# A change to a kernel

A Trainium2 kernel in raw Bass. Each change is traced through the code before it is run; then its result is given, and at the end why.

## The kernel

This version passes the check below. Parts that the changes do not touch are left out, as marked.

~~~python
# ... lines 1 to 4 stand in the diff
F32 = mybir.dt.float32
F32R = mybir.dt.float32r
ALU = mybir.AluOpType
ACT = mybir.ActivationFunctionType
AX = mybir.AxisListType
P = 128
D = 256
DK = D // P
EPS = 1e-5
BANK = 512
N_KEYS = 12544
TILES = N_KEYS // P
CHUNK_TILES = 4
CHUNK = CHUNK_TILES * P
TAIL_TILES = TILES % CHUNK_TILES
N_FULL = TILES // CHUNK_TILES
X0_HEADS = 16
X0_DK = 64
X0_DV = D // X0_HEADS
# ... lines 24 to 26 left out
A0_HEADS, A0_KV, A0_DH = 16, 4, 16
HID = 1024
# ... lines 29 to 34 stand in the diff
        self.sem, self.n = sem, 0
    def mark(self, inst):
        inst.then_inc(self.sem, 1)
        self.n += 1
        return (self.sem, self.n)
class Link:
    def __init__(self, sem, consumer, step=1):
        self.sem, self.consumer, self.step, self.n = sem, consumer, step, 0
    def sent_by(self, inst):
        inst.then_inc(self.sem, self.step)
    def wait(self):
        self.n += self.step
        self.consumer.wait_ge(self.sem, self.n)
# ... lines 48 to 51 left out
def build(nc, a, out):
    ctx = ExitStack()
    PE, AC, DV, GP, SP = nc.tensor, nc.scalar, nc.vector, nc.gpsimd, nc.sync
    def sb(name, shape, dt=F32, stack=ctx):
        return stack.enter_context(nc.sbuf_tensor(name, [P] + list(shape), dt))
    def sem(name):
        return ctx.enter_context(nc.semaphore(name))
    pe, ac, dv, gp = (Done(sem("s_" + n)) for n in ("pe", "act", "dve", "pool"))
    seen = {}
    def wait(eng, *points):
        for s, v in points:
            key = (id(eng), id(s))
            if seen.get(key, 0) < v:
                eng.wait_ge(s, v)
                seen[key] = v
    n_loads = [0]
    def load(dst, src, eng=SP):
        n_loads[0] += 1
        s = sem(f"s_load{n_loads[0]}")
        eng.dma_start(dst, src).then_inc(s, 16)
        return (s, 16)
    def settle(consumers):
        for eng, links in consumers.items():
# ... lines 75 to 79 left out
    ps = ctx.enter_context(nc.psum_tensor("ps", [P, 8, BANK], F32))
    ident = sb("ident", [P])
# ... lines 82 to 85 left out
    pos = sb("pos", [N_EXPERTS])
    pos99 = sb("pos99", [N_EXPERTS])
# ... lines 88 to 92 left out
    wait(GP, c0)
    GP.affine_select(out=ident[:, :], in_=ident[:, :], compare_op=ALU.not_equal, fill=1.0,
                     base=0, pattern=[[-1, P]], channel_multiplier=1)
    GP.affine_select(out=mask4[:, :], in_=mask4[:, :], compare_op=ALU.is_ge, fill=0.0,
                     base=0, pattern=[[-32, 4]], channel_multiplier=1)
    c1 = gp.mark(GP.affine_select(out=mask2[:, :], in_=mask2[:, :], compare_op=ALU.is_ge, fill=0.0,
                                  base=0, pattern=[[-64, 2]], channel_multiplier=1))
    wait(GP, c1)
    GP.affine_select(out=mask4[:, :], in_=mask4[:, :], compare_op=ALU.is_ge, fill=0.0,
                     base=31, pattern=[[32, 4]], channel_multiplier=-1)
    GP.affine_select(out=mask2[:, :], in_=mask2[:, :], compare_op=ALU.is_ge, fill=0.0,
                     base=63, pattern=[[64, 2]], channel_multiplier=-1)
# ... lines 105 to 110 left out
    xbuf = [sb("x_even", [D]), sb("x_odd", [D])]
    xn = sb("xn", [D])
    xnT = sb("xnT", [DK, P])
# ... lines 114 to 116 left out
    last = {"x": None, "xn_free": []}
# ... lines 118 to 124 stand in the diff
        readers[b] = []
        return b
# ... lines 127 to 130 left out
    def read_by(b, point, n=1):
        for i in range(n):
            readers[b + i].append(point)
    flip = [0]
    def copy_out(dst, src, banks, after, mul=None, eng=None):
        flip[0] += 1
        use_act = flip[0] % 2 if eng is None else eng == "act"
        if use_act:
            wait(AC, *after)
            i = AC.copy(dst, src) if mul is None else AC.mul(dst, src, mul)
            p = ac.mark(i)
        else:
            wait(DV, *after)
            i = (DV.tensor_copy(dst, src) if mul is None
                 else DV.tensor_scalar(dst, src, mul, None, ALU.mult))
            p = dv.mark(i)
        for b in banks:
            read_by(b, p)
        return p
    def matmuls(dst, pairs):
# ... lines 151 to 157 stand in the diff
        for i in range(0, len(blocks), per):
            part = blocks[i:i + per]
            b = next_bank()
            wait(PE, *after)
            for j, blk in enumerate(part):
                t = PE.transpose(ps[:, b, j * P:j * P + rows], blk, ident[0:rows, 0:rows])
# ... lines 164 to 171 stand in the diff
        s0 = dv.mark(DV.bn_stats(stat[:, 0:6], x[:, :]))
        wait(DV, s0)
        s1 = dv.mark(DV.bn_aggr(mv[:, :], stat[:, 0:6]))
        wait(DV, s1)
        s2 = dv.mark(DV.tensor_scalar(mv[:, 1:2], mv[:, 1:2], EPS, None, ALU.add))
        wait(GP, s2)
        s2 = gp.mark(GP.tensor_tensor(rstd[:, :], mv[:, 1:2], minus_half[:, :], ALU.pow))
        wait(DV, s2, *last["xn_free"])
        s3 = dv.mark(DV.tensor_scalar(xn[:, :], x[:, :], mv[:, 0:1], rstd[:, 0:1], ALU.subtract, ALU.mult))
        tp = transposed(lambda i, n: xnT[:, :, :], [xn[:, k * P:(k + 1) * P] for k in range(DK)], [s3])
        last["xn_free"] = tp
        return s3, tp
    def add_to_x(branch, after, banks=()):
        x, y = xbuf[state["x"]], xbuf[1 - state["x"]]
        wait(DV, *after)
        last["x"] = dv.mark(DV.tensor_tensor(y[:, :], x[:, :], branch, ALU.add))
        for b in banks:
            read_by(b, last["x"])
        state["x"] = 1 - state["x"]
# ... lines 191 to 196 stand in the diff
        SP.wait_ge(s, 16)
# ... lines 198 to 203 stand in the diff
        wk_hi, wk_lo = (sb(f"wk_{part}", [DK, X0_HEADS * X0_DK], F32R, st) for part in ("hi", "lo"))
# ... lines 205 to 210 left out
        ctx_free = Link(sem("s_ctx_free"), SP)
# ... lines 212 to 220 stand in the diff
        wk_in, wq_in = (a["L0_xattn_" + n].rearrange("(k p) n -> p k n", p=P) for n in ("wk", "wq"))
# ... lines 222 to 226 left out
        def split(hi, lo, w, cols, ld):
            wait(AC, ld)
            t = ac.mark(AC.copy(hi[:, :, cols], w[:, :, cols]))
            wait(DV, t, ld)
            return dv.mark(DV.tensor_tensor(lo[:, :, cols], w[:, :, cols], hi[:, :, cols], ALU.subtract))
        def queries(half, xnT_ok):
            b = next_bank()
            wait(PE, ld_wq[half], *xnT_ok)
# ... lines 235 to 239 left out
            scale, parts = float(X0_DK) ** -0.5, []
# ... lines 241 to 247 left out
            for rows, src, hs in parts:
                for dst in (top, low):
                    t = dv.mark(DV.scalar_tensor_tensor(out=q_lo[dst, hs, :], in0=src, scalar=scale,
# ... lines 251 to 262 stand in the diff
        dm = sb("dm", [X0_HEADS], stack=st)
# ... lines 264 to 269 stand in the diff
        init = gp.mark(GP.memset(vals[1][:, :, :, X0_DV:PADV], 1.0))
# ... lines 271 to 281 left out
        piece_from_dve = Link(sem("l_piece_from_dve"), PE)
# ... lines 283 to 285 left out
        out_kept = Link(sem("l_out_kept"), PE)
        alpha_ok = Link(sem("l_alpha_ok"), DV)
        self_dv = Link(sem("l_self_dv"), DV)
        S = lambda i: ps[:, 2 * i:2 * i + 2, :]
        T0, T1, K, O = (ps[:, b, :] for b in (4, 5, 6, 7))
        consumers = {
            PE: [to_turn, kept0, kept1, piece_from_act, piece_from_dve, k_kept, out_kept] + sem_ctx,
# ... lines 293 to 296 left out
        def k_products(slot, p, nt, K=K, free=False, wait_kept=True):
# ... lines 298 to 307 left out
        def k_high(p, nt, K=K):
# ... lines 309 to 312 left out
        def k_low(p, nt, K=K):
# ... lines 314 to 362 left out
        def exps(slot, p, nt):
            to_exp.wait()
            for j in range(2):
                i = AC.activation(probs[p % 2][:, j, 0:nt * P], S(p % 2)[:, j, 0:nt * P], ACT.Exp,
                                  bias=negm[slot][:, 2 * p + j:2 * p + j + 1], scale=1.0)
            to_turn.sent_by(i)
            if p == PAIRS - 1:
                alpha_ok.sent_by(AC.activation(alpha[:, :], dm[:, :], ACT.Exp))
# ... lines 371 to 398 left out
        def out_piece():
            for q in range(QUADS):
                m = PE.transpose(T0[:, q * P:(q + 1) * P], outT[:, q, :], ident[:, :])
            piece_to_dve.sent_by(m)
        def add_out():
            alpha_ok.wait()
            self_dv.sent_by(DV.tensor_tensor(acc[:, :, :], acc[:, :, :], bc(alpha[:, :], VW), ALU.mult))
            piece_to_dve.wait()
            self_dv.wait()
            piece_from_dve.sent_by(DV.tensor_tensor(
                acc[:, :, :], acc[:, :, :], T0.rearrange("p (h c) -> p h c", c=PADV)[:, :, 0:VW], ALU.add))
# ... lines 410 to 485 left out
        _, xnT_ok = layer_norm()
# ... lines 487 to 498 left out
        piece_from_dve.wait()
# ... lines 500 to 506 left out
        piece_from_dve.wait()
        v_piece(0, 1)
        keep_v(0, 1)
        for _ in key_banks[1:]:
            k_kept.wait()
        wait(PE, q_ok, init, *[r for b in range(8) for r in readers[b]])
# ... lines 513 to 516 left out
        load_chunk(0, 2)
# ... lines 518 to 523 stand in the diff
        with nc.Fori(0, n_loop) as i:
# ... lines 525 to 531 left out
        kept1.wait()
# ... lines 533 to 552 stand in the diff
    def softmax_heads(st, s_banks, n_heads, masked, after):
        banks = list(range(s_banks, s_banks + n_heads * P // BANK))
        per = BANK // P
# ... lines 556 to 635 stand in the diff
        wqT_f = wqT[:, :, :, :].rearrange("p k h c -> p k (h c)")
# ... lines 637 to 653 left out
        v_ok = copy_out(vp[:, :, 0:A0_DH], ps[:, bv, 0:KV].rearrange("p (g c) -> p g c", c=A0_DH), [bv],
                        [tv, zero], eng="act")
# ... lines 656 to 666 stand in the diff
            for j in range(G4):
# ... lines 668 to 672 left out
        b = next_bank()
# ... lines 674 to 713 stand in the diff
        h_ok = None
        for half in range(2):
# ... lines 716 to 722 left out
            for i in range(4):
                o = half * 4 + i
                wait(AC, ta)
                t = ac.mark(AC.activation(gate[:, o, :], ps[:, ba, i * P:(i + 1) * P], ACT.Silu,
                                          scale=scale[:, o:o + 1]))
                wait(DV, t, tb)
                h_ok = dv.mark(DV.scalar_tensor_tensor(
                    out=hT[0][:, o, :], in0=ps[:, bb, i * P:(i + 1) * P],
# ... lines 731 to 738 stand in the diff
                if o % 4 == 0:
# ... lines 740 to 742 left out
                if o % 4 == 3:
                    wait(AC, t)
                    for i in range(4):
                        q = o - 3 + i
                        s = (2 + n) * HB + q
# ... lines 748 to 754 stand in the diff
        y = sb("f_y", [D], stack=st)
        wait(DV, t, ld_s3)
# ... lines 757 to 789 stand in the diff
        w2_rows = a["L1_ffn_routed_w2"].rearrange("e (b p) n -> e p b n", p=P)
        sem_w = [Link(sem(f"s_expert{i}"), PE, 32) for i in range(E_UNROLL)]
# ... lines 792 to 798 stand in the diff
        scratch = sb("x1_scratch", [D], stack=st)
        const = sb("x1_const", [1], stack=st)
        wait(DV, enc_ok, ld_sim)
# ... lines 802 to 807 left out
        wait(DV, t, ld_bsim)
# ... lines 809 to 816 left out
        src = ps[:, b, 0:D].rearrange("p (k c) -> p k c", c=P)
# ... lines 818 to 828 left out
        acc = sb("x1_acc", [W], stack=st)
# ... lines 830 to 905 left out
        def step(n, last=N_FULL, free=False):
# ... lines 907 to 915 left out
        wait(PE, gT_ok, ones_in, init)
        wait(DV, init)
        wait(AC, init)
        for b in range(8):
            wait(PE, *readers[b])
# ... lines 921 to 939 left out
# ... lines 940 to 945 stand in the diff
# ... lines 946 to 952 left out
# ... lines 953 to 964 stand in the diff
# ... lines 965 to 968 left out
        t = ac.mark(AC.activation(small[:, 3:4], small[:, 1:2], ACT.Exp, bias=small[:, 2:3], scale=1.0))
# ... lines 970 to 975 stand in the diff
        t = matmuls(ps[:, b, D:W], [(weights[:, :], ones[:, 0:1])])
# ... lines 977 to 979 left out
# ... lines 980 to 985 stand in the diff
# ... lines 986 to 992 left out
# ... lines 993 to 1019 stand in the diff
        v = sb("a1_v", [HID], stack=st)
        q_ok, v_ok = [], []
        for half in range(2):
# ... lines 1023 to 1037 left out
        s0 = next_banks(4)
        after = []
        wait(PE, *q_ok)
        for o in range(HB):
# ... lines 1042 to 1057 stand in the diff
        for half in range(2):
# ... lines 1059 to 1069 left out
        b = next_bank()
# ... lines 1071 to 1101 stand in the diff
        n_t = [0]
# ... lines 1103 to 1160 stand in the diff
        r_dve = Link(sem("e_r_dve"), PE)
        y_full = Link(sem("e_y_full"), DV)
        y_kept = Link(sem("e_y_kept"), PE)
        w_free = Link(sem("e_w_free"), SP)
        consumers = {PE: [r_act, r_dve, y_kept] + sem_w, AC: [h_act], DV: [h_dve, y_full], SP: [w_free]}
        def up(n, w1, bias, free=False):
# ... lines 1167 to 1207 left out
            down(n, exp_w2[(n - 1) % E_UNROLL], comb[:, column(e)])
# ... lines 1209 to 1221 stand in the diff
        with nc.Fori(0, n_loop) as i:
# ... lines 1223 to 1226 left out
            settle(consumers)
# ... lines 1228 to 1237 stand in the diff
       "L0_ffn_h1_w", "L0_ffn_h1_s", "L0_ffn_h2_w", "L0_ffn_h2_s", "L0_ffn_w3_w", "L0_ffn_w3_s",
# ... lines 1239 to 1254 left out
~~~

## The check

Each version is built for the chip and then run in the instruction-level simulator with its race detector on. The run must end, and the outputs must be finite and agree with the reference within bounds. A version can fail by a data race, a semaphore race, a deadlock, NaN or inf, wrong values, a read of memory that it has not written, or a refusal by the build. The simulator fills memory that was never written with NaN and refuses most reads of bytes that still belong to an earlier tile.

## Change 1, to the kernel above

~~~diff
--- before.py
+++ after.py
@@ -1,4 +1,5 @@
 from contextlib import ExitStack
+from itertools import chain
 import concourse.bass as bass
 from concourse import mybir
 import numpy as np
@@ -29,6 +30,8 @@
 HB = HID // P
 A1_HEADS, A1_DH = 16, 64
 N_EXPERTS = 16
+SIDE = (4, 5, 5, 5, 6)
+SIDE1 = (4, 3, 3, 3, 3)
 E_UNROLL = 4
 class Done:
     def __init__(self, sem):
@@ -118,7 +121,10 @@
     state = {"x": 0}
     readers = {b: [] for b in range(8)}
     turn = [0]
+    busy = set()
     def next_bank():
+        while turn[0] % 8 in busy:
+            turn[0] += 1
         b = turn[0] % 8
         turn[0] += 1
         wait(PE, *readers[b])
@@ -151,7 +157,7 @@
         for i, (l, r) in enumerate(pairs):
             m = PE.matmul(dst, l, r, start=(i == 0), stop=(i == len(pairs) - 1))
         return pe.mark(m)
-    def transposed(dst, blocks, after):
+    def transposed(dst, blocks, after, eng=None):
         points = []
         per = BANK // P
         rows = blocks[0].shape[0]
@@ -164,8 +170,20 @@
             t = pe.mark(t)
             points.append(copy_out(dst(i, len(part)),
                                    ps[:, b, 0:len(part) * P].rearrange("p (n c) -> p n c", c=P)[:, :, 0:rows],
-                                   [b], [t]))
+                                   [b], [t], eng=eng))
         return points
+    def weight_T(ok, wT, w, n_out, n_in, ld, eng=None):
+        per = BANK // P
+        for k in range(n_in):
+            for i in range(0, n_out, per):
+                m = min(per, n_out - i)
+                ok += transposed(
+                    lambda _, n: wT[:, k, i * P:(i + n) * P].rearrange("p (n c) -> p n c", c=P),
+                    [w[:, o, k * P:(k + 1) * P] for o in range(i, i + m)], [ld], eng)
+                yield
+    def beside(work, n=10 ** 6):
+        for _ in zip(range(n), work):
+            pass
     def layer_norm():
         x = xbuf[state["x"]]
         wait(DV, last["x"])
@@ -191,6 +209,7 @@
     def bc(ap, n):
         return ap.unsqueeze(ap.ndim).to_broadcast(list(ap.shape) + [n])
     def finish():
+        layer0.close()
         wait(SP, last["x"])
         s = sem("s_out")
         SP.dma_start(out.rearrange("b s d -> (b s) d"), xbuf[state["x"]][:, :]).then_inc(s, 16)
@@ -198,6 +217,15 @@
         ctx.close()
     ld_x = load(xbuf[0][:, :], a["x"].rearrange("b s d -> (b s) d"))
     last["x"] = ld_x
+    KV = A0_KV * A0_DH
+    layer0 = ExitStack()
+    a0_wq = sb("a0_wq", [DK, D], stack=layer0)
+    a0_wk = sb("a0_wk", [D], stack=layer0)
+    a0_wv = sb("a0_wv", [D], stack=layer0)
+    a0_wo = sb("a0_wo", [DK, D], stack=layer0)
+    f_w1, f_w2 = sb("f_w1", [HB, D], stack=layer0), sb("f_w2", [HB, D], stack=layer0)
+    f_w3 = sb("f_w3", [DK, HID], stack=layer0)
+    f_h1 = sb("f_h1", [HB, HID], stack=layer0)
     ctx_rows = a["ctx_1024"].rearrange("b s d -> (b s) d")
     st = ExitStack()
     with st:
@@ -212,9 +240,14 @@
         def load_ctx(slot, rows, nt):
             sem_ctx[slot].sent_by(SP.dma_start(ctx_nat[slot][:, 0:nt, :],
                                               rows.rearrange("(p t) d -> p t d", t=nt)))
-        wq = sb("x0_wq", [DK, X0_HEADS * X0_DK], stack=st)
-        wk = sb("x0_wk", [DK, X0_HEADS * X0_DK], stack=st)
-        wv = sb("x0_wv", [DK, D], stack=st)
+        keys = sb("keys", [X0_HEADS, CHUNK], F32R, st)
+        raw = ExitStack()
+        wq = sb("x0_wq", [DK, X0_HEADS * X0_DK], stack=raw)
+        wk = sb("x0_wk", [DK, X0_HEADS * X0_DK], stack=raw)
+        wv = sb("x0_wv", [DK, D], stack=raw)
+        raw.close()
+        probs = [sb(f"probs{i}", [2, CHUNK], stack=st) for i in range(2)]
+        probsT = [sb(f"probsT{i}", [4, CHUNK], stack=st) for i in range(2)]
         tail_rows = TAIL_TILES * P
         full_chunks = ctx_rows[tail_rows:N_KEYS, :].rearrange("(c p t) d -> c p t d", p=P, t=CHUNK_TILES)
         halves = [slice(n * BANK, (n + 1) * BANK) for n in range(2)]
@@ -251,12 +284,9 @@
                                                         in1=q_hi[rows, hs, :], op0=ALU.mult, op1=ALU.subtract))
             read_by(b, t)
             return t
-        keys = sb("keys", [X0_HEADS, CHUNK], F32R, st)
         ctxT_hi = [sb(f"ctxT_hi{i}", [DK, CHUNK], F32R, st) for i in range(2)]
         ctxT_lo = [sb(f"ctxT_lo{i}", [DK, CHUNK], F32R, st) for i in range(2)]
         vals = [sb(f"vals{i}", [CHUNK_TILES, X0_HEADS, PADV], stack=st) for i in range(2)]
-        probs = [sb(f"probs{i}", [2, CHUNK], stack=st) for i in range(2)]
-        probsT = [sb(f"probsT{i}", [4, CHUNK], stack=st) for i in range(2)]
         outT = sb("outT", [QUADS, P], stack=st)
         negm = [sb(f"negm{i}", [X0_HEADS], stack=st) for i in range(2)]
         negc = sb("negc", [X0_HEADS], stack=st)
@@ -264,6 +294,8 @@
         alpha = sb("alpha", [X0_HEADS], stack=st)
         VW = X0_DV + 1
         acc = sb("acc", [X0_HEADS, VW], stack=st)
+        den = sb("x0_den", [X0_HEADS], stack=st)
+        y = sb("x0_y", [X0_HEADS, X0_DV], stack=st)
         GP.memset(negm[1][:, :], 3e38)
         GP.memset(acc[:, :, :], 0.0)
         GP.memset(vals[0][:, :, :, X0_DV:PADV], 1.0)
@@ -518,6 +550,13 @@
         load_chunk(1, 3)
         chunk(0, TAIL_TILES, 0, 2)
         load_chunk(0, 4)
+        ld_a0 = [load(a0_wq[:, :, :], a["L0_attn_Wq"].rearrange("(k p) n -> p k n", p=P)),
+                 load(a0_wk[0:KV, :], a["L0_attn_Wk"]),
+                 load(a0_wv[0:KV, :], a["L0_attn_Wv"]),
+                 load(a0_wo[:, :, :], a["L0_attn_Wo"].rearrange("(k p) n -> p k n", p=P))]
+        ld_w1, ld_w2, ld_w3, ld_h1 = [
+            load(w[:, :, :], a[n].rearrange("(b p) i -> p b i", p=P))
+            for w, n in ((f_w1, "L0_ffn_w1_w"), (f_w2, "L0_ffn_w2_w"), (f_w3, "L0_ffn_w3_w"), (f_h1, "L0_ffn_h1_w"))]
         chunk(1, CHUNK_TILES, TAIL_TILES, 2)
         settle(consumers)
         n_loop = (N_FULL - 4) // 2
@@ -533,20 +572,7 @@
         for half in range(2):
             weighted(N_FULL % 2, QUADS - 1, CHUNK_TILES, half)
         keep_out()
-        out_kept.wait()
-        out_piece()
-        add_out()
-        piece_from_dve.wait()
-        DV.wait_ge(piece_from_dve.sem, piece_from_dve.n)
-        DV.wait_ge(piece_from_dve.sem, piece_from_dve.n)
-        den = sb("x0_den", [X0_HEADS], stack=st)
-        y = sb("x0_y", [X0_HEADS, X0_DV], stack=st)
-        t = dv.mark(DV.reciprocal(den[:, :], acc[:, :, X0_DV]))
-        wait(DV, t)
-        t = dv.mark(DV.tensor_tensor(y[:, :, :], acc[:, :, 0:X0_DV], bc(den[:, :], X0_DV), ALU.mult))
-        add_to_x(y[:, :, :].rearrange("p h c -> p (h c)"), [t])
-        for b in range(8):
-            readers[b] = [last["x"]]
+        phase1_read = pe.mark(PE.transpose(K[:, 0:P], ident[:, :], ident[:, :]))
     def join():
         for e in (PE, AC, DV, GP, SP):
             wait(e, *[(d.sem, d.n) for d in (pe, ac, dv, gp) if d.n])
@@ -556,80 +582,116 @@
         name = "sm1" if masked else "sm0"
         e = sb(name + "_e", [n_heads, P], stack=st)
         mx, sm = sb(name + "_max", [n_heads], stack=st), sb(name + "_sum", [n_heads], stack=st)
-        for n, b in enumerate(banks):
+        def exps(n):
+            b = banks[n]
             hs = slice(n * per, (n + 1) * per)
             src = ps[:, b, :].rearrange("p (h c) -> p h c", c=P)
             wait(DV, after[n])
             if masked:
-                t = copy_out(e[:, hs, :], src, [b], [after[n]], eng="act")
-                wait(GP, t)
-                t = gp.mark(GP.affine_select(out=e[:, hs, :], in_=e[:, hs, :], compare_op=ALU.is_ge,
-                                             fill=-1e10, base=0, pattern=[[0, per], [-1, P]],
-                                             channel_multiplier=1))
-                wait(DV, t)
+                wait(DV, in_mask[n])
                 src = e[:, hs, :]
             t = dv.mark(DV.tensor_reduce(mx[:, hs], src, AX.X, ALU.max))
             wait(DV, t)
             t = dv.mark(DV.tensor_tensor(e[:, hs, :], src, bc(mx[:, hs], P), ALU.subtract))
             read_by(b, t)
             wait(AC, t)
-            t = ac.mark(AC.activation(e[:, hs, :], e[:, hs, :], ACT.Exp))
-            wait(DV, t)
+            return ac.mark(AC.activation(e[:, hs, :], e[:, hs, :], ACT.Exp))
+        in_mask = []
+        for n, b in enumerate(banks if masked else []):
+            hs = slice(n * per, (n + 1) * per)
+            t = copy_out(e[:, hs, :], ps[:, b, :].rearrange("p (h c) -> p h c", c=P), [b], [after[n]], eng="act")
+            wait(GP, t)
+            in_mask.append(gp.mark(GP.affine_select(
+                out=e[:, hs, :], in_=e[:, hs, :], compare_op=ALU.is_ge, fill=-1e10, base=0,
+                pattern=[[0, per], [-1, P]], channel_multiplier=1)))
+        points = [exps(0)]
+        for n in range(len(banks)):
+            if n + 1 < len(banks):
+                points.append(exps(n + 1))
+            hs = slice(n * per, (n + 1) * per)
+            wait(DV, points[n])
             t = dv.mark(DV.tensor_reduce(sm[:, hs], e[:, hs, :], AX.X, ALU.add))
             wait(DV, t)
             t = dv.mark(DV.reciprocal(sm[:, hs], sm[:, hs]))
             wait(DV, t)
             t = dv.mark(DV.tensor_tensor(e[:, hs, :], e[:, hs, :], bc(sm[:, hs], P), ALU.mult))
             yield e, t
-    join()
+    G4 = A0_HEADS // A0_KV
+    wo = sb("a0_wo_padded", [DK, A0_HEADS, 32], stack=layer0)
+    wqT = sb("a0_wqT", [DK, A0_HEADS, 32], stack=layer0)
+    wkT = sb("a0_wkT", [DK, A0_KV, G4, 32], stack=layer0)
+    wvT = sb("a0_wvT", [DK, KV], stack=layer0)
+    woT = sb("a0_woT", [A0_KV, D], stack=layer0)
+    vp = sb("a0_v", [A0_KV, 32], stack=layer0)
+    w1T, w2T = sb("f_w1T", [DK, HID], stack=layer0), sb("f_w2T", [DK, HID], stack=layer0)
+    w3T = sb("f_w3T", [HB, D], stack=layer0)
+    h1T = sb("f_h1T", [HB, HID], stack=layer0)
+    f_h2 = sb("f_h2", [HB, HID], stack=layer0)
+    hT = [sb(f"f_hT{i}", [HB, P], stack=layer0) for i in range(2)]
+    scale_rows = sb("f_scale_rows", [P], stack=layer0)
+    scale_names = ["L0_ffn_w1_s", "L0_ffn_w2_s", "L0_ffn_h1_s", "L0_ffn_h2_s"]
+    scale = sb("f_scale", [len(scale_names) * HB], stack=layer0)
+    s3 = sb("f_w3_s", [D], stack=layer0)
+    busy.update((4, 7))
+    for b in range(8):
+        readers[b] = []
+    wait(GP, phase1_read)
+    wait(AC, phase1_read)
+    for buf in (wo, wqT, wkT, vp):
+        flat = buf[(slice(None),) * (len(buf.shape))]
+        zero = gp.mark(GP.memset(flat, 0.0))
+    wait(AC, ld_a0[3], zero)
+    wo_ok = ac.mark(AC.copy(wo[:, :, :, 0:A0_DH], a0_wo[:, :, :].rearrange("p k (h c) -> p k h c", c=A0_DH)))
+    out_kept.wait()
+    out_piece()
+    add_out()
+    piece_from_dve.wait()
+    DV.wait_ge(piece_from_dve.sem, piece_from_dve.n)
+    t = dv.mark(DV.reciprocal(den[:, :], acc[:, :, X0_DV]))
+    wait(DV, t)
+    t = dv.mark(DV.tensor_tensor(y[:, :, :], acc[:, :, 0:X0_DV], bc(den[:, :], X0_DV), ALU.mult))
+    add_to_x(y[:, :, :].rearrange("p h c -> p (h c)"), [t])
+    wait(PE, *ld_a0)
+    b = next_bank()
+    for k in range(DK):
+        for o in range(DK):
+            t = PE.transpose(ps[:, b, (k * DK + o) * P:(k * DK + o + 1) * P],
+                             a0_wq[:, o, k * P:(k + 1) * P], ident[:, :])
+    t = pe.mark(t)
+    wqT_ok = copy_out(wqT[:, :, :, 0:A0_DH], ps[:, b, :].rearrange("p (k h c) -> p k h c", k=DK, c=A0_DH),
+                      [b], [t, zero], eng="act")
+    b = next_bank()
+    for n, w in enumerate((a0_wk, a0_wv)):
+        for k in range(DK):
+            c = (n * DK + k) * KV
+            t = PE.transpose(ps[:, b, c:c + KV], w[0:KV, k * P:(k + 1) * P], ident[0:KV, 0:KV])
+    t = pe.mark(t)
+    src = ps[:, b, 0:DK * KV].rearrange("p (k g c) -> p k g c", k=DK, c=A0_DH)
+    for j in range(G4):
+        wkT_ok = copy_out(wkT[:, :, :, j, 0:A0_DH], src, [b], [t, zero], eng="act")
+    wvT_ok = copy_out(wvT[:, :, :], ps[:, b, DK * KV:2 * DK * KV].rearrange("p (k c) -> p k c", k=DK),
+                      [b], [t], eng="act")
+    w1_ok, w2_ok, h1_ok, w3_ok, h2_ok = [], [], [], [], []
+    sem_h2 = sem("s_load_h2")
+    h2T = f_h1
+    ffn_weights = chain(
+        weight_T(w1_ok, w1T, f_w1, HB, DK, ld_w1, "act"), weight_T(w2_ok, w2T, f_w2, HB, DK, ld_w2, "act"),
+        weight_T(h1_ok, h1T, f_h1, HB, HB, ld_h1, "act"), weight_T(w3_ok, w3T, f_w3, DK, HB, ld_w3, "act"),
+        weight_T(h2_ok, h2T, f_h2, HB, HB, (sem_h2, 16), "act"))
+    wo_flat = wo[:, :, :, :].rearrange("p k h c -> p k (h c)")
+    beside(ffn_weights, 2)
+    _, xnT_ok = layer_norm()
+    busy.clear()
+    woT_ok = transposed(
+        lambda i, n: woT[:, i // DK:(i + n) // DK, :].rearrange("p g (k c) -> p (g k) c", c=P),
+        [wo_flat[:, k, g * P:(g + 1) * P] for g in range(A0_KV) for k in range(DK)], [wo_ok], "act")
+    wait(SP, last["x"])
+    SP.dma_start(f_h2[:, :, :], a["L0_ffn_h2_w"].rearrange("(b p) i -> p b i", p=P)).then_inc(sem_h2, 16)
+    ld_scales = [load(scale_rows[n * HB:(n + 1) * HB, :], a[name].rearrange("(b c) -> b c", c=P))
+                 for n, name in enumerate(scale_names)]
+    ld_s3 = load(s3[:, :], a["L0_ffn_w3_s"].partition_broadcast(P))
     st = ExitStack()
     with st:
-        G4 = A0_HEADS // A0_KV
-        wq = sb("a0_wq", [DK, D], stack=st)
-        wk_ = sb("a0_wk", [D], stack=st)
-        wv_ = sb("a0_wv", [D], stack=st)
-        wo = sb("a0_wo", [DK, A0_HEADS, 32], stack=st)
-        z = sb("a0_wo_raw", [DK, D], stack=st)
-        KV = A0_KV * A0_DH
-        ld = [load(wq[:, :, :], a["L0_attn_Wq"].rearrange("(k p) n -> p k n", p=P)),
-              load(wk_[0:KV, :], a["L0_attn_Wk"]),
-              load(wv_[0:KV, :], a["L0_attn_Wv"]),
-              load(z[:, :, :], a["L0_attn_Wo"].rearrange("(k p) n -> p k n", p=P))]
-        wqT = sb("a0_wqT", [DK, A0_HEADS, 32], stack=st)
-        wkT = sb("a0_wkT", [DK, A0_KV, G4, 32], stack=st)
-        wvT = sb("a0_wvT", [DK, KV], stack=st)
-        woT = sb("a0_woT", [A0_KV, D], stack=st)
-        vp = sb("a0_v", [A0_KV, 32], stack=st)
-        for buf in (wo, wqT, wkT, vp):
-            flat = buf[(slice(None),) * (len(buf.shape))]
-            zero = gp.mark(GP.memset(flat, 0.0))
-        wait(PE, *ld)
-        b = next_bank()
-        for k in range(DK):
-            for o in range(DK):
-                t = PE.transpose(ps[:, b, (k * DK + o) * P:(k * DK + o + 1) * P],
-                                 wq[:, o, k * P:(k + 1) * P], ident[:, :])
-        t = pe.mark(t)
-        wqT_ok = copy_out(wqT[:, :, :, 0:A0_DH], ps[:, b, :].rearrange("p (k h c) -> p k h c", k=DK, c=A0_DH),
-                          [b], [t, zero])
-        b = next_bank()
-        for n, w in enumerate((wk_, wv_)):
-            for k in range(DK):
-                c = (n * DK + k) * KV
-                t = PE.transpose(ps[:, b, c:c + KV], w[0:KV, k * P:(k + 1) * P], ident[0:KV, 0:KV])
-        t = pe.mark(t)
-        src = ps[:, b, 0:DK * KV].rearrange("p (k g c) -> p k g c", k=DK, c=A0_DH)
-        for j in range(G4):
-            wkT_ok = copy_out(wkT[:, :, :, j, 0:A0_DH], src, [b], [t, zero], eng="dve")
-        wvT_ok = copy_out(wvT[:, :, :], ps[:, b, DK * KV:2 * DK * KV].rearrange("p (k c) -> p k c", k=DK),
-                          [b], [t], eng="dve")
-        wait(DV, ld[3], zero)
-        t = dv.mark(DV.tensor_copy(wo[:, :, :, 0:A0_DH], z[:, :, :].rearrange("p k (h c) -> p k h c", c=A0_DH)))
-        wo_flat = wo[:, :, :, :].rearrange("p k h c -> p k (h c)")
-        woT_ok = transposed(
-            lambda i, n: woT[:, i // DK:(i + n) // DK, :].rearrange("p g (k c) -> p (g k) c", c=P),
-            [wo_flat[:, k, g * P:(g + 1) * P] for g in range(A0_KV) for k in range(DK)], [t])
-        _, xnT_ok = layer_norm()
         wait(PE, *xnT_ok, wqT_ok, wkT_ok, wvT_ok, *woT_ok)
         qT = sb("a0_qT", [A0_KV, P], stack=st)
         kbd = sb("a0_kbd", [A0_KV, G4, P], stack=st)
@@ -656,11 +718,14 @@
         s0 = next_banks(A0_KV)
         wait(PE, q_ok, kbd_ok, v_ok)
         after = [matmuls(ps[:, s0 + g, :], [(qT[:, g, :], kbd[:, g, :, :])]) for g in range(A0_KV)]
-        pT = sb("a0_pT", [A0_HEADS, P], stack=st)
+        pT = kbd[:, :, :, :].rearrange("p g j c -> p (g j) c")
         pT_ok = []
+        busy.update(range(s0, s0 + A0_KV))
         for g, (e, t) in enumerate(softmax_heads(st, s0, A0_HEADS, False, after)):
+            beside(ffn_weights, SIDE[g])
             pT_ok += transposed(lambda i, n: pT[:, g * G4:(g + 1) * G4, :],
                                 [e[:, g * G4 + j, :] for j in range(G4)], [t])
+        busy.clear()
         b = next_bank()
         for g in range(A0_KV):
             wait(PE, pT_ok[g])
@@ -674,40 +739,17 @@
         wait(PE, t)
         t = matmuls(ps[:, b, 0:D], [(oT[:, g, :], woT[:, g, :]) for g in range(A0_KV)])
         add_to_x(ps[:, b, 0:D], [t], [b])
-    join()
-    st = ExitStack()
+    st = layer0
     with st:
-        rows = sb("f_rows", [P], stack=st)
-        names = ["L0_ffn_w1_s", "L0_ffn_w2_s", "L0_ffn_h1_s", "L0_ffn_h2_s"]
-        ld_s = [load(rows[n * HB:(n + 1) * HB, :], a[s].rearrange("(b c) -> b c", c=P))
-                for n, s in enumerate(names)]
-        scale = sb("f_scale", [len(names) * HB], stack=st)
-        s3 = sb("f_w3_s", [D], stack=st)
-        ld_s3 = load(s3[:, :], a["L0_ffn_w3_s"].partition_broadcast(P))
-        w1, w2 = sb("f_w1", [HB, D], stack=st), sb("f_w2", [HB, D], stack=st)
-        h1, h2 = sb("f_h1", [HB, HID], stack=st), sb("f_h2", [HB, HID], stack=st)
-        w3 = sb("f_w3", [DK, HID], stack=st)
-        ld_w = [load(w[:, :, :], a[n].rearrange("(b p) i -> p b i", p=P))
-                for w, n in ((w1, "L0_ffn_w1_w"), (w2, "L0_ffn_w2_w"), (h1, "L0_ffn_h1_w"),
-                             (h2, "L0_ffn_h2_w"), (w3, "L0_ffn_w3_w"))]
         b = next_bank()
-        wait(PE, *ld_s)
-        ns = len(names) * HB
-        t = pe.mark(PE.transpose(ps[:, b, 0:ns], rows[0:ns, :], ident[0:ns, 0:ns]))
-        scale_ok = copy_out(scale[:, :], ps[:, b, 0:ns], [b], [t], eng="dve")
-        def weight_T(w, name, n_out, n_in, ld):
-            wT = sb(name, [n_in, n_out * P], stack=st)
-            ok = []
-            for k in range(n_in):
-                ok += transposed(
-                    lambda i, n: wT[:, k, i * P:(i + n) * P].rearrange("p (n c) -> p n c", c=P),
-                    [w[:, o, k * P:(k + 1) * P] for o in range(n_out)], [ld])
-            return wT, ok
-        w1T, w1_ok = weight_T(w1, "f_w1T", HB, DK, ld_w[0])
-        w2T, w2_ok = weight_T(w2, "f_w2T", HB, DK, ld_w[1])
+        wait(PE, *ld_scales)
+        ns = len(scale_names) * HB
+        t = pe.mark(PE.transpose(ps[:, b, 0:ns], scale_rows[0:ns, :], ident[0:ns, 0:ns]))
+        scale_ok = copy_out(scale[:, :], ps[:, b, 0:ns], [b], [t], eng="act")
+        beside(ffn_weights, SIDE[4])
         _, xnT_ok = layer_norm()
-        hT = [sb(f"f_hT{i}", [HB, P], stack=st) for i in range(2)]
-        gate = sb("f_gate", [HB, P], stack=st)
+        beside(ffn_weights)
+        gate = hT[1]
         wait(PE, *xnT_ok, *w1_ok, *w2_ok)
         wait(AC, scale_ok)
         wait(DV, scale_ok)
@@ -731,8 +773,7 @@
                     scalar=scale[:, HB + o:HB + o + 1], in1=gate[:, o, :], op0=ALU.mult, op1=ALU.mult))
             read_by(ba, t)
             read_by(bb, h_ok)
-        for n, w in enumerate((h1, h2)):
-            wT, w_ok = weight_T(w, f"f_h{n + 1}T", HB, HB, ld_w[2 + n])
+        for n, (wT, w_ok) in enumerate(((h1T, h1_ok), (h2T, h2_ok))):
             wait(PE, h_ok, *w_ok)
             src, dst = hT[n % 2], hT[1 - n % 2]
             for o in range(HB):
@@ -748,7 +789,6 @@
                         h_ok = ac.mark(AC.activation(dst[:, q, :], ps[:, b, i * P:(i + 1) * P], ACT.Gelu,
                                                      scale=scale[:, s:s + 1]))
                     read_by(b, h_ok)
-        w3T, w3_ok = weight_T(w3, "f_w3T", DK, HB, ld_w[4])
         b = next_bank()
         wait(PE, h_ok, *w3_ok)
         t = matmuls(ps[:, b, 0:D], [(hT[0][:, k, :], w3T[:, k, :]) for k in range(HB)])
@@ -757,33 +797,58 @@
         t = dv.mark(DV.tensor_tensor(y[:, :], ps[:, b, 0:D], s3[:, :], ALU.mult))
         read_by(b, t)
         add_to_x(y[:, :], [t])
-    join()
-    shared_w1 = sb("m_shared_w1", [DK, HID], stack=ctx)
-    shared_w2 = sb("m_shared_w2", [HB, D], stack=ctx)
-    exp_w1 = [sb(f"m_w1_{i}", [DK, HID], stack=ctx) for i in range(E_UNROLL)]
-    exp_w2 = [sb(f"m_w2_{i}", [HB, D], stack=ctx) for i in range(E_UNROLL)]
     RING = 6
     W = D + 1
+    ctx_one = [sb(f"ctx_one{i}", [CHUNK_TILES, W]) for i in range(RING)]
+    wsim = sb("x1_wsim", [3, D])
+    bsim = sb("x1_bsim", [1])
+    shared_w1 = sb("m_shared_w1", [DK, HID])
+    shared_w2 = sb("m_shared_w2", [HB, D])
+    exp_w1 = [sb(f"m_w1_{i}", [DK, HID]) for i in range(E_UNROLL)]
+    exp_w2 = [sb(f"m_w2_{i}", [HB, D]) for i in range(E_UNROLL)]
+    E = N_EXPERTS
+    rw = sb("m_router", [DK, E])
+    eb_ = sb("m_bias", [E])
+    b1 = sb("m_b1_rows", [P])
+    sb1 = sb("m_sb1_rows", [P])
+    b1T = sb("m_b1T", [E, HB])
+    sb1T = sb("m_sb1T", [HB])
+    b2 = sb("m_b2", [D])
+    sb2 = sb("m_sb2", [D])
+    a1_wT = [sb(f"a1_wT{n}", [DK, HID]) for n in range(3)]
+    a1_woT = sb("a1_woT", [HB, D])
+    a1_w = [exp_w2[2][:, :, :], exp_w2[3][:, :, :], exp_w1[3][:, :, :].rearrange("p k (b d) -> p (k b) d", d=D)]
+    a1_wo = exp_w1[2]
     st = ExitStack()
     with st:
-        wsim = sb("x1_wsim", [3, D], stack=st)
-        bsim = sb("x1_bsim", [1], stack=st)
-        ld_sim = load(wsim[:, :, :], a["L1_xattn_w_sim"].rearrange("(n d) -> n d", n=3).partition_broadcast(P))
-        ld_bsim = load(bsim[:, :], a["L1_xattn_b_sim"].partition_broadcast(P))
-        ctx_one = [sb(f"ctx_one{i}", [CHUNK_TILES, W], stack=st) for i in range(RING)]
+        wait(SP, *w3_ok)
         sem_ctx1 = [Link(sem(f"s1_ctx{i}"), PE, 16) for i in range(RING)]
         ctx1_free = Link(sem("s1_ctx_free"), SP)
-        for i in range(RING):
-            ones_in = gp.mark(GP.memset(ctx_one[i][:, :, D:W], 1.0))
         def load_ctx1(n, src, nt=CHUNK_TILES):
             sem_ctx1[n % RING].sent_by(SP.dma_start(ctx_one[n % RING][:, 0:nt, 0:D], src))
         load_ctx1(0, ctx_rows[0:TAIL_TILES * P, :].rearrange("(p t) d -> p t d", t=TAIL_TILES), TAIL_TILES)
-        for n in range(1, RING):
+        load_ctx1(1, full_chunks[0])
+        ld_sim = load(wsim[:, :, :], a["L1_xattn_w_sim"].rearrange("(n d) -> n d", n=3).partition_broadcast(P))
+        ld_bsim = load(bsim[:, :], a["L1_xattn_b_sim"].partition_broadcast(P))
+        for n in range(2, RING):
             load_ctx1(n, full_chunks[n - 1])
+        wait(GP, *w3_ok)
+        for i in range(RING):
+            ones_in = gp.mark(GP.memset(ctx_one[i][:, :, D:W], 1.0))
+        join()
         wqv = sb("x1_wqv", [4 * DK, D], stack=st)
         bqv = sb("x1_bqv", [D], stack=st)
         ld_qv = [load(wqv[:, :, :], a["L1_xattn_W_qv"].rearrange("(b p) n -> p b n", p=P)),
                  load(bqv[:, :], a["L1_xattn_b_qv"].partition_broadcast(P))]
+        ld_a1 = [load(w, a["L1_attn_" + n].rearrange("n h m -> (n h) m").rearrange("(b p) m -> p b m", p=P), AC)
+                 for w, n in zip(a1_w, "QKV")]
+        ld_a1.append(load(a1_wo[:, :, :], a["L1_attn_O"].rearrange("(k p) n -> p k n", p=P), AC))
+        ld_small = [load(rw[:, :, :], a["L1_ffn_router_w"].rearrange("(k p) n -> p k n", p=P), AC),
+                    load(eb_[:, :], a["L1_ffn_expert_bias"].partition_broadcast(P), AC),
+                    load(b1[:, :], a["L1_ffn_routed_b1"].rearrange("e (b c) -> (e b) c", c=P), AC),
+                    load(sb1[0:HB, :], a["L1_ffn_shared_b1"].rearrange("e (b c) -> (e b) c", c=P), AC),
+                    load(b2[0:E, :], a["L1_ffn_routed_b2"], AC),
+                    load(sb2[:, :], a["L1_ffn_shared_b2"].rearrange("e d -> (e d)").partition_broadcast(P), AC)]
         ld_shared = [load(shared_w1[:, :, :], a["L1_ffn_shared_w1"].rearrange("s (k p) n -> p (s k) n", p=P), AC),
                      load(shared_w2[:, :, :], a["L1_ffn_shared_w2"].rearrange("s (b p) n -> p (s b) n", p=P), AC)]
         w1_rows = a["L1_ffn_routed_w1"].rearrange("e (k p) n -> e p k n", p=P)
@@ -792,7 +857,7 @@
         def load_expert(slot, e, eng=SP):
             eng.dma_start(exp_w1[slot][:, :, :], w1_rows[e]).then_inc(sem_w[slot].sem, 16)
             eng.dma_start(exp_w2[slot][:, :, :], w2_rows[e]).then_inc(sem_w[slot].sem, 16)
-        for i in range(E_UNROLL):
+        for i in range(2):
             load_expert(i, i, AC)
         enc_ok, encT_ok = layer_norm()
         g = sb("x1_g", [D], stack=st)
@@ -940,6 +1005,15 @@
         t = dv.mark(DV.drain())
         for b in range(8):
             readers[b] = [t]
+        w_ok, woT_ok = [], []
+        def turn_o():
+            for i in range(0, HB, 2):
+                woT_ok.extend(transposed(
+                    lambda _, n: a1_woT[:, i:i + 2, :].rearrange("p b (k c) -> p (b k) c", c=P),
+                    [a1_wo[:, k, b * P:(b + 1) * P] for b in (i, i + 1) for k in range(DK)], [ld_a1[3]], "act"))
+                yield
+        attn_weights = chain(*[weight_T(w_ok, t, w, HB, DK, l, "act") for t, w, l in zip(a1_wT, a1_w, ld_a1)],
+                             turn_o())
         hat = sb("x1_hat", [D], stack=st)
         eh = sb("x1_eh", [D], stack=st)
         eb = sb("x1_eb", [D], stack=st)
@@ -953,12 +1027,14 @@
         eh_ok = dv.mark(DV.tensor_tensor(eh[:, :], xn[:, :], hat[:, :], ALU.mult))
         fin = N_FULL % RING
         t = dv.mark(DV.tensor_tensor(small[:, 1:2], const[:, :], negm[:, fin:fin + 1], ALU.subtract))
+        beside(attn_weights, SIDE1[0])
         b = next_bank()
         wait(PE, t)
         t = pe.mark(PE.transpose(ps[0:1, b, 0:P], small[:, 1:2], ident[:, :]))
         wait(DV, t)
         t = dv.mark(DV.tensor_reduce(row[0:1, 0:1], ps[0:1, b, 0:P], AX.X, ALU.max))
         read_by(b, t)
+        beside(attn_weights, SIDE1[1])
         b = next_bank()
         wait(PE, t)
         t = matmuls(ps[:, b, 0:1], [(ones[0:1, :], row[0:1, 0:1])])
@@ -970,6 +1046,7 @@
         wait(DV, t)
         weights = sb("x1_weights", [P], stack=st)
         t = dv.mark(DV.tensor_scalar(weights[:, :], ones[:, :], small[:, 3:4], None, ALU.mult))
+        beside(attn_weights, SIDE1[2])
         b = next_bank()
         wait(PE, t)
         matmuls(ps[:, b, 0:D], [(weights[:, :], xn[:, :])])
@@ -980,6 +1057,7 @@
         t = dv.mark(DV.scalar_tensor_tensor(out=eb[:, :], in0=ps[:, b, 0:D], scalar=small[:, 4:5],
                                             in1=xn[:, :], op0=ALU.mult, op1=ALU.mult))
         read_by(b, t)
+        beside(attn_weights, SIDE1[3])
         featT = sb("x1_featT", [3 * DK, P], stack=st)
         blocks = [f[:, k * P:(k + 1) * P] for f in (hat, eh, eb) for k in range(DK)]
         f_ok = transposed(lambda i, n: featT[:, i:i + n, :], blocks, [hat_ok, eh_ok, t])
@@ -993,27 +1071,16 @@
         t = dv.mark(DV.tensor_tensor(y[:, :], ps[:, b, 0:D], bqv[:, :], ALU.add))
         read_by(b, t)
         add_to_x(y[:, :], [t])
+    beside(attn_weights, SIDE1[4])
     join()
     st = ExitStack()
     with st:
-        wn = [sb(f"a1_w{n}", [HB, D], stack=st) for n in "qkv"]
-        ld = [load(w[:, :, :], a["L1_attn_" + n].rearrange("n h m -> (n h) m").rearrange("(b p) m -> p b m", p=P))
-              for w, n in zip(wn, "QKV")]
-        wo = sb("a1_wo", [DK, HID], stack=st)
-        ld_o = load(wo[:, :, :], a["L1_attn_O"].rearrange("(k p) n -> p k n", p=P))
-        wT, w_ok = [], []
-        for n, (w, l) in enumerate(zip(wn, ld)):
-            t = sb(f"a1_wT{n}", [DK, HID], stack=st)
-            wT.append(t)
-            for k in range(DK):
-                w_ok += transposed(
-                    lambda i, m: t[:, k, i * P:(i + m) * P].rearrange("p (n c) -> p n c", c=P),
-                    [w[:, o, k * P:(k + 1) * P] for o in range(HB)], [l])
-        woT = sb("a1_woT", [HB, D], stack=st)
-        woT_ok = transposed(
-            lambda i, n: woT[:, i // DK:(i + n) // DK, :].rearrange("p b (k c) -> p (b k) c", c=P),
-            [wo[:, k, b * P:(b + 1) * P] for b in range(HB) for k in range(DK)], [ld_o])
         _, xnT_ok = layer_norm()
+        beside(attn_weights)
+        wait(SP, *w_ok, *woT_ok)
+        for i in range(2, E_UNROLL):
+            load_expert(i, i)
+        wT, woT = a1_wT, a1_woT
         wait(PE, *xnT_ok, *w_ok)
         qT = sb("a1_qT", [HB, P], stack=st)
         kbd = sb("a1_kbd", [HB, 2, P], stack=st)
@@ -1042,16 +1109,17 @@
             t = matmuls(ps[:, s0 + o // 2, o % 2 * 2 * P:(o % 2 + 1) * 2 * P], [(qT[:, o, :], kbd[:, o, :, :])])
             if o % 2:
                 after.append(t)
-        for half in range(2):
-            b = next_bank()
-            t = matmuls(ps[:, b, :], [(xnT[:, k, :], wT[2][:, k, half * BANK:(half + 1) * BANK]) for k in range(DK)])
-            v_ok.append(copy_out(v[:, half * BANK:(half + 1) * BANK], ps[:, b, :], [b], [t], eng="act"))
-        last["xn_free"] = [t]
         pT = sb("a1_pT", [A1_HEADS, P], stack=st)
         pT_ok = []
-        for n, (e, t) in enumerate(softmax_heads(st, s0, A1_HEADS, True, after)):
+        for n, (e, e_ok) in enumerate(softmax_heads(st, s0, A1_HEADS, True, after)):
+            if n == 0:
+                for half in range(2):
+                    b = next_bank()
+                    t = matmuls(ps[:, b, :], [(xnT[:, k, :], wT[2][:, k, half * BANK:(half + 1) * BANK]) for k in range(DK)])
+                    v_ok.append(copy_out(v[:, half * BANK:(half + 1) * BANK], ps[:, b, :], [b], [t], eng="act"))
+                last["xn_free"] = [t]
             pT_ok += transposed(lambda i, m: pT[:, n * 4:(n + 1) * 4, :],
-                                [e[:, n * 4 + j, :] for j in range(4)], [t])
+                                [e[:, n * 4 + j, :] for j in range(4)], [e_ok], "act")
         zT = sb("a1_zT", [HB, P], stack=st)
         z_ok = []
         wait(PE, *v_ok)
@@ -1071,31 +1139,22 @@
         wait(PE, *z_ok, *woT_ok)
         t = matmuls(ps[:, b, 0:D], [(zT[:, o, :], woT[:, o, :]) for o in range(HB)])
         add_to_x(ps[:, b, 0:D], [t], [b])
+    b = next_bank()
+    wait(PE, *ld_small)
+    PE.transpose(ps[:, b, 0:P], b1[:, :], ident[:, :])
+    t = pe.mark(PE.transpose(ps[:, b, P:P + HB], sb1[0:HB, :], ident[0:HB, 0:HB]))
+    b1_ok = copy_out(b1T[:, :, :], ps[:, b, 0:P].rearrange("p (e b) -> p e b", b=HB), [b], [t], eng="act")
+    sb1_ok = copy_out(sb1T[:, :], ps[:, b, P:P + HB], [b], [t], eng="act")
     join()
     st = ExitStack()
     with st:
-        E = N_EXPERTS
-        rw = sb("m_router", [DK, E], stack=st)
-        eb_ = sb("m_bias", [E], stack=st)
-        b1 = sb("m_b1_rows", [P], stack=st)
-        sb1 = sb("m_sb1_rows", [P], stack=st)
-        b2 = sb("m_b2", [D], stack=st)
-        sb2 = sb("m_sb2", [D], stack=st)
-        lds = [load(rw[:, :, :], a["L1_ffn_router_w"].rearrange("(k p) n -> p k n", p=P)),
-               load(eb_[:, :], a["L1_ffn_expert_bias"].partition_broadcast(P)),
-               load(b1[:, :], a["L1_ffn_routed_b1"].rearrange("e (b c) -> (e b) c", c=P)),
-               load(sb1[0:HB, :], a["L1_ffn_shared_b1"].rearrange("e (b c) -> (e b) c", c=P)),
-               load(b2[0:E, :], a["L1_ffn_routed_b2"]),
-               load(sb2[:, :], a["L1_ffn_shared_b2"].rearrange("e d -> (e d)").partition_broadcast(P))]
-        b1T = sb("m_b1T", [E, HB], stack=st)
-        sb1T = sb("m_sb1T", [HB], stack=st)
-        b = next_bank()
-        wait(PE, *lds)
-        PE.transpose(ps[:, b, 0:P], b1[:, :], ident[:, :])
-        t = pe.mark(PE.transpose(ps[:, b, P:P + HB], sb1[0:HB, :], ident[0:HB, 0:HB]))
-        b1_ok = copy_out(b1T[:, :, :], ps[:, b, 0:P].rearrange("p (e b) -> p e b", b=HB), [b], [t], eng="dve")
-        sb1_ok = copy_out(sb1T[:, :], ps[:, b, P:P + HB], [b], [t], eng="dve")
         _, xnT_ok = layer_norm()
+        acc = sb("m_acc", [D], stack=st)
+        acc1 = sb("m_acc1", [D], stack=st)
+        accs = [acc, acc1]
+        wait(GP, last["x"], *ld_small)
+        acc_ok = gp.mark(GP.tensor_tensor(acc[:, :], xbuf[state["x"]][:, :], sb2[:, :], ALU.add))
+        busy.update(range(6))
         b = next_bank()
         wait(PE, *xnT_ok)
         t = matmuls(ps[:, b, 0:E], [(xnT[:, k, :], rw[:, k, :]) for k in range(DK)])
@@ -1103,58 +1162,44 @@
         def tmp(n):
             n_t[0] += 1
             return sb(f"m_t{n_t[0]}", [n], stack=st)
-        def chain(inst):
+        def then(inst):
             p = dv.mark(inst)
             wait(DV, p)
             return p
         lg = tmp(E)
-        wait(DV, t, *lds)
-        t = chain(DV.tensor_tensor(lg[:, :], ps[:, b, 0:E], eb_[:, :], ALU.add))
+        wait(DV, t, *ld_small)
+        t = then(DV.tensor_tensor(lg[:, :], ps[:, b, 0:E], eb_[:, :], ALU.add))
         read_by(b, t)
         tops, hots = [], []
         for n in range(2):
             m, eq, cand, first_, hot = tmp(1), tmp(E), tmp(E), tmp(1), tmp(E)
-            chain(DV.tensor_reduce(m[:, :], lg[:, :], AX.X, ALU.max))
-            chain(DV.tensor_scalar(eq[:, :], lg[:, :], m[:, 0:1], None, ALU.is_equal))
-            chain(DV.scalar_tensor_tensor(out=cand[:, :], in0=eq[:, :], scalar=-99.0, in1=pos99[:, :],
+            then(DV.tensor_reduce(m[:, :], lg[:, :], AX.X, ALU.max))
+            then(DV.tensor_scalar(eq[:, :], lg[:, :], m[:, 0:1], None, ALU.is_equal))
+            then(DV.scalar_tensor_tensor(out=cand[:, :], in0=eq[:, :], scalar=-99.0, in1=pos99[:, :],
                                           op0=ALU.mult, op1=ALU.add))
-            chain(DV.tensor_reduce(first_[:, :], cand[:, :], AX.X, ALU.min))
-            chain(DV.tensor_scalar(hot[:, :], pos[:, :], first_[:, 0:1], None, ALU.is_equal))
+            then(DV.tensor_reduce(first_[:, :], cand[:, :], AX.X, ALU.min))
+            then(DV.tensor_scalar(hot[:, :], pos[:, :], first_[:, 0:1], None, ALU.is_equal))
             tops.append(m)
             hots.append(hot)
             if n == 0:
                 rest = tmp(E)
-                chain(DV.scalar_tensor_tensor(out=rest[:, :], in0=hot[:, :], scalar=-3e38, in1=lg[:, :],
+                then(DV.scalar_tensor_tensor(out=rest[:, :], in0=hot[:, :], scalar=-3e38, in1=lg[:, :],
                                               op0=ALU.mult, op1=ALU.add))
                 lg = rest
         d, e2, s, r, w2_ = tmp(1), tmp(1), tmp(1), tmp(1), tmp(1)
         comb, comb1 = tmp(E), tmp(E)
-        t = chain(DV.tensor_tensor(d[:, :], tops[1][:, :], tops[0][:, :], ALU.subtract))
+        t = then(DV.tensor_tensor(d[:, :], tops[1][:, :], tops[0][:, :], ALU.subtract))
         wait(AC, t)
         t = ac.mark(AC.activation(e2[:, :], d[:, :], ACT.Exp))
         wait(DV, t)
-        chain(DV.tensor_scalar(s[:, :], e2[:, :], 1.0, None, ALU.add))
-        chain(DV.reciprocal(r[:, :], s[:, :]))
-        chain(DV.tensor_tensor(w2_[:, :], e2[:, :], r[:, :], ALU.mult))
-        chain(DV.tensor_scalar(comb1[:, :], hots[0][:, :], r[:, 0:1], None, ALU.mult))
-        t = chain(DV.scalar_tensor_tensor(out=comb[:, :], in0=hots[1][:, :], scalar=w2_[:, 0:1], in1=comb1[:, :],
+        then(DV.tensor_scalar(s[:, :], e2[:, :], 1.0, None, ALU.add))
+        then(DV.reciprocal(r[:, :], s[:, :]))
+        then(DV.tensor_tensor(w2_[:, :], e2[:, :], r[:, :], ALU.mult))
+        then(DV.tensor_scalar(comb1[:, :], hots[0][:, :], r[:, 0:1], None, ALU.mult))
+        t = then(DV.scalar_tensor_tensor(out=comb[:, :], in0=hots[1][:, :], scalar=w2_[:, 0:1], in1=comb1[:, :],
                                           op0=ALU.mult, op1=ALU.add))
-        b = next_bank()
-        wait(PE, t)
-        t = pe.mark(PE.transpose(ps[0:E, b, 0:P], comb[:, :], ident[:, :]))
-        combT = sb("m_combT", [P], stack=st)
-        t = copy_out(combT[0:E, :], ps[0:E, b, 0:P], [b], [t], eng="dve")
-        b = next_bank()
-        wait(PE, t)
-        t = matmuls(ps[:, b, 0:D], [(combT[0:E, :], b2[0:E, :])])
-        acc = sb("m_acc", [D], stack=st)
-        wait(DV, t)
-        acc_ok = dv.mark(DV.tensor_tensor(acc[:, :], ps[:, b, 0:D], sb2[:, :], ALU.add))
-        read_by(b, acc_ok)
+        comb_ok = t
         hid = [sb(f"m_hid{i}", [HB, P], stack=st) for i in range(2)]
-        acc1 = sb("m_acc1", [D], stack=st)
-        accs = [acc, acc1]
-        acc1_ok = gp.mark(GP.memset(acc1[:, :], 0.0))
         h_act = Link(sem("e_h_act"), AC)
         h_dve = Link(sem("e_h_dve"), DV)
         r_act = Link(sem("e_r_act"), PE)
@@ -1209,13 +1254,23 @@
         column = lambda e: slice(e, e + 1) if isinstance(e, int) else bass.ds(e, 1)
         b1T_flat = b1T[:, :, :].rearrange("p e b -> p (e b)")
         bias_rows = lambda e, o: b1T_flat[:, column(e * HB + o)]
-        wait(PE, *ld_shared, *[r for b in range(8) for r in readers[b]])
-        wait(DV, acc_ok, acc1_ok, b1_ok, sb1_ok)
+        wait(PE, *ld_shared, *[r for b in range(6) for r in readers[b]])
+        wait(DV, b1_ok, sb1_ok)
         wait(AC, b1_ok, sb1_ok)
         up(0, shared_w1, lambda o: sb1T[:, o:o + 1])
         sem_w[0].wait()
         up(1, exp_w1[0], lambda o: bias_rows(0, o))
+        b = next_bank()
+        wait(PE, comb_ok)
+        t = pe.mark(PE.transpose(ps[0:E, b, 0:P], comb[:, :], ident[:, :]))
+        combT = sb("m_combT", [P], stack=st)
+        t = copy_out(combT[0:E, :], ps[0:E, b, 0:P], [b], [t], eng="dve")
+        wait(DV, acc_ok)
         down(0, shared_w2, None)
+        b = next_bank()
+        wait(PE, t)
+        t = matmuls(ps[:, b, 0:D], [(combT[0:E, :], b2[0:E, :])])
+        wait(DV, copy_out(acc1[:, :], ps[:, b, 0:D], [b], [t], eng="dve"))
         step(1, 0, False)
         settle(consumers)
         n_loop = (E - E_UNROLL) // E_UNROLL
@@ -1228,10 +1283,9 @@
         for e in range(1 + n_loop * E_UNROLL, E - 1):
             step(e + 1, e, False)
         down(E, exp_w2[(E - 1) % E_UNROLL], comb[:, E - 1:E])
-        y = sb("m_y", [D], stack=st)
         DV.drain()
-        t = dv.mark(DV.tensor_tensor(y[:, :], acc[:, :], acc1[:, :], ALU.add))
-        add_to_x(y[:, :], [t])
+        last["x"] = dv.mark(DV.tensor_tensor(xbuf[1 - state["x"]][:, :], acc[:, :], acc1[:, :], ALU.add))
+        state["x"] = 1 - state["x"]
     return finish()
 INS = ["x", "ctx_1024", "L0_xattn_wq", "L0_xattn_wk", "L0_xattn_wv", "L0_attn_Wq", "L0_attn_Wk",
        "L0_attn_Wv", "L0_attn_Wo", "L0_ffn_w1_w", "L0_ffn_w1_s", "L0_ffn_w2_w", "L0_ffn_w2_s",
~~~

### Trace

1. The hunks in order.
- Import `chain`; add `SIDE`, `SIDE1` and the `busy` set in `next_bank`. `transposed` takes `eng`; `weight_T` becomes a generator driven by `beside`.
- `layer0` holds a0_wq/wk/wv/wo and f_w1/w2/w3/h1 ahead of phase 1.
- `raw` (x0_wq, x0_wk, x0_wv) closes at once, so `probs` and `probsT` lie over it. `den` and `y` move up.
- Layer 0 weight loads are issued inside phase 1. The end of phase 1 gains `phase1_read` in bank 6 (K).
- A `join()` goes. Softmax is staggered by one group, `pT` aliases `kbd`, `gate` aliases `hT[1]`, `h2T` aliases `f_h1`.
- The second `join()` moves below the ctx_one, wsim and bsim loads, which now follow `w3_ok`.
- a1 weights are staged in experts 2 and 3. The MoE starts `acc` from x + sb2 on Pool and `acc1` from the b2 product, with banks 0-5 busy.

2. Names. `from itertools import chain` would be shadowed if `build` still defined `chain`; that helper is now `then`, and every printed call is renamed. `beside` uses `zip(range(n), work)` with the range first, so no extra step is consumed when n runs out. The `lambda _, n` in `weight_T` is called at once, so late binding of k and i is harmless.

3. Overlay of raw weights. Can ACT write `probs` while x0_wq is still read? `exps` waits `to_exp`, which follows scores built from q and the keys; those need the splits (`lo = w - hi`) and the query product. The value path per chunk needs a form of wv; whether it reads raw `wv` or a split copy is in left-out lines 205 to 210 and the v code. The F32R hi/lo ctxT and the `split` helper point to split copies, but this stays unprinted.

4. Phase 1 space in bytes. Early layer0: 2048+1024+1024+2048+3*8192+32768 = 63488. Visible phase 1: wk_hi/lo 16384, keys 32768, probs 8192, probsT 16384, ctxT 16384, vals about 16384, outT 2048, acc 1088, y 1024. Adding estimates for ctx_nat 8192, q 16384 and wv parts 4096 gives about 139.8 KB. With a base near 5.4 KB the total is about 208.7 KB (decimal) against about 212,800 bytes. The left-out allocations prevent an exact sum; no overflow is shown.

5. Layer 0 space. Late buffers: wo, wqT, wkT, woT 4*4096, wvT and vp 1024, w1T/w2T/w3T 24576, h1T and f_h2 65536, hT 8192, scale_rows 512, scale 128, s3 1024, total 117376. With 63488 and the base: about 186.3 KB. Attention adds kbd 8192, e 8192, qT, oT and perhaps another 2048 each, giving about 209 KB. The reuse of kbd as pT is what keeps this below the limit.

6. Removed join. Early writes are the Pool memsets of wo, wqT, wkT and vp, ACT's copies, and w1T k=0 from `beside(ffn_weights, 2)`, all within the first 25600 bytes of the old phase 1 space. That is the wk, wv and first q area, read by PE. `wait(GP, phase1_read)` and `wait(AC, phase1_read)` cover it, since the Trainium skill's TensorE page says MATMULs complete in program order. acc, alpha, outT, den and y lie far above. Could the f_h2 DMA hit acc or y? `wait(SP, last["x"])` precedes it, and last["x"] is the DVE add that reads y. Later h1T writes on ACT wait on PE transposes issued after the layer_norm transposes, which waited on s3. That closes it.

7. Banks. `readers[b] = []` drops the history. Banks 0-3 were read by DVE max and ACT exp, and PE had waited `to_turn`. Bank 5 closes on `kept1.wait()`, and bank 6 on `k_kept`, needed before keys are read. Bank 4 is DVE's in `add_out` and bank 7 is `keep_out`'s source: both sit in `busy` until after layer_norm, when PE has waited `out_kept`, `piece_from_dve` and s3.

8. DVE order in the tail. One of two identical `DV.wait_ge(piece_from_dve.sem, ...)` lines goes; the other still orders the acc write before `reciprocal`. `self_dv.wait()` still orders the two acc updates.

9. Generator counts. w1 4 steps, w2 4, h1 16, w3 8, h2 16. Consumed: 2, then 4+5+5+5 reaches 21, then 6 reaches 27, then the rest. h2 begins at step 33 after h1 ended at 24, so h2T overwrites f_h1 only after its transposes; the ACT copy waits a later PE mark. The h2 load is issued before any wait on `sem_h2`, so no deadlock.

10. Aliases. pT group g covers kbd[:, g]. Its copy waits a PE transpose issued after all four score matmuls. gate = hT[1]: DVE's reads end by `h_ok`; ACT writes hT[1] only after PE matmuls that waited `h_ok`.

11. Softmax. `exps(n+1)` is emitted before group n's sum; both slices of e are disjoint, and each DVE dependency has its wait. Unmasked, scores stay in busy banks while weight transposes run. Masked, all four ACT copies register readers before the first yield. In a1 two v banks and two pT banks follow s0+3, and the third pT transpose wraps to s0, whose reader is waited. No overwrite.

12. Second join. ctx_one takes 6*4112 = 24672 bytes before alignment, wsim and bsim end at about 27.8 KB, and f_w3 ends at 30720. The overlaid sources are a0 weights and f_w1/w2/w3. `wait(SP, *w3_ok)` and `wait(GP, *w3_ok)` follow ACT copies that follow PE reads of all of them; the ACT read of a0_wo precedes on the same strictly FIFO queue, and its completion was waited by PE through `wo_ok`. Everything above follows `join()`.

13. a1 staging. Q, K and V sit in exp_w2[2], exp_w2[3] and exp_w1[3] as 8 by 256, where (k b) merges 2*4 blocks of 256. O is in exp_w1[2]. Steps 12+4 = 16 equal 4+3+3+3+3. `wait(SP, *w_ok, *woT_ok)` precedes `load_expert(2)` and `(3)`; slots 0 and 1 are disjoint.

14. MoE. Pool adds SBUF operands only. x enters acc once and the last line writes acc + acc1 to the other x buffer, so the sum matches. `wait(DV, acc_ok)` precedes `down(0)`, and the acc1 copy is waited before step 1. `next_bank` yields only 6 or 7; PE waits readers of 0-5. The banks of `up` and `down` are left out; nothing printed contradicts 0-5.

15. No fault is established. The riskiest new access is the f_h2 DMA over phase 1's upper buffers, closed by `wait(SP, last["x"])`, with the early Pool memsets closed by `wait(GP, phase1_read)`. Residual risk lies in unprinted uses of raw wv and in SBUF totals. The forecast is a pass.

Verdict before the run: it passes the check (chance of passing: 82 in 100).

### Result

The version passed the check.

## Why change 1 passed

A near version failed with a data race:

~~~text
RaceCondition: Single-core race (core 0)
READ(sm1_e) without proper synchronization with prior op WRITE(sm1_e) which is DVE instruction #1327, but this READ is only synchronized with DVE instructions through #1320.
Prior Instruction I-5235 : DVE TensorTensor wait:S[s_dve]>=102 out=[dt.float32@sm1_e_set:[[2048, 128], [1, 512]]] in=[dt.float32@sm1_e_set:[[2048, 128], [1, 512]], dt.float32@sm1_sum_set:[[16, 128], [1, 4], [0, 128]]] op=AluOpType.mult  update:S[s_dve]++1
[cut]
~~~

From that version to this one:

~~~diff
--- before.py
+++ after.py
@@ -1112,5 +1112,5 @@
         pT = sb("a1_pT", [A1_HEADS, P], stack=st)
         pT_ok = []
-        for n, (e, t) in enumerate(softmax_heads(st, s0, A1_HEADS, True, after)):
+        for n, (e, e_ok) in enumerate(softmax_heads(st, s0, A1_HEADS, True, after)):
             if n == 0:
                 for half in range(2):
@@ -1120,5 +1120,5 @@
                 last["xn_free"] = [t]
             pT_ok += transposed(lambda i, m: pT[:, n * 4:(n + 1) * 4, :],
-                                [e[:, n * 4 + j, :] for j in range(4)], [t], "act")
+                                [e[:, n * 4 + j, :] for j in range(4)], [e_ok], "act")
         zT = sb("a1_zT", [HB, P], stack=st)
         z_ok = []
~~~

The easiest break is in the a1 loop. When `n == 0`, the value products are issued between the yield of group 0 and its transposes, and they assign `t = matmuls(...)`. The loop therefore unpacks `for n, (e, e_ok) in enumerate(...)` and gives `[e_ok]` to `transposed`. That makes PE wait for the DVE mark of the final multiply, `DV.tensor_tensor(e[:, hs, :], ..., ALU.mult)`, which `softmax_heads` yields without any wait of its own.

The near version unpacked `(e, t)` and passed `[t]`. For group 0 that `t` was by then the PE mark of the second value product, so nothing made the transposes wait for the multiply. The message names this write: DVE #1327, a `mult` into `sm1_e` of 512 elements per partition (four heads of 128) that reads `sm1_sum`. The reader was ordered only through DVE #1320. The message does not name the reader; it is likely a PE transpose of group 0, the only group for which `t` is overwritten.

The deciding rule comes from the message, and the Trainium skill's overview of the architecture agrees: engines run in parallel and synchronise only through semaphores. `last["xn_free"] = [t]` rightly keeps the matmul mark, because those products read `xnT`.

On a chip. No chip run of this version is shown, and a pass in the simulator leaves that open.

The trace in hindsight. The forecast was right. Step 1 miscounts the joins: the diff removes two `join()` calls, the one before layer 0's attention and the one between that attention and the feed-forward part, and it is the third that moves below the `ctx_one` loads. Steps 6 and 12 follow that count, so the removal of the join between attention and feed-forward, after which `f_y` is allocated where the attention buffers were, was never examined; the pass shows no fault there. Step 11 came nearest to the deciding place: it checked the DVE waits and banks of the staggered softmax, but it never followed the yielded point to the transposes past the inner `t = matmuls(...)`. The step counts (33 for the first h2 step, 16 for a1) and the byte sums 63488, 117376 and 24672 hold when recounted. Steps 3, 4, 6, 7 and 14 lean partly on left-out lines: the uses of raw `wv`, unprinted allocations, the phase 1 layout, the bank waits and the banks of `up` and `down`. The pass settles, for the simulator's check, the doubts over `wv` and the space totals.

To carry over. When work is inserted between receiving a completion point and using it, check whether the inserted lines rebind that variable. Confirm that the consumer still waits on the engine that wrote its operand, directly or through another engine that has waited for that write.
